# A change to a kernel

A Trainium2 kernel in Tile for eight cores. Each change is traced through the code before it is run; then its result is given, and at the end why.

## The inputs

From the reference program:

~~~python
kernel_name = 'mk_metaformer_d1_conv_nchw128_r2_b13d08'
~~~

The reference program's inputs, by name, type and shape, before any split over the cores:

~~~text
x: bfloat16 [4, 64, 128, 128]
L0_conv_Wq: bfloat16 [64, 64]
L0_conv_bq: bfloat16 [64]
L0_conv_Wkv: bfloat16 [64, 128]
L0_conv_bkv: bfloat16 [128]
L0_conv_rel_bias: bfloat16 [225, 4]
L0_conv_Wproj: bfloat16 [64, 64]
L0_conv_bproj: bfloat16 [64]
L0_ffn_router_w: bfloat16 [64, 8]
L0_ffn_router_b: bfloat16 [8]
L0_ffn_expert_w: bfloat16 [8, 64, 64]
L0_ffn_expert_b: bfloat16 [8, 64]
~~~

## The kernel

This version passes the check below.

~~~python
import numpy as np
import concourse.bass as bass
import concourse.tile as tile
from concourse import mybir
from concourse.libnrt import PhysicalAddress, get_dma_mask_from_physical
DT = mybir.dt
BF, F32 = DT.bfloat16, DT.float32
ALU = mybir.AluOpType
ACTF = mybir.ActivationFunctionType
AX = mybir.AxisListType
ENG = mybir.EngineType
def input_shard_spec():
    return {"x": (("core_a", "core_b"), None, None, None)}
def _core(arm, rank):
    base = int(arm) % 128
    base -= base % 8
    for pnc in range(8):
        pa = PhysicalAddress.from_phys(base + pnc, node_id=arm.node_id_4)
        if pa.to_logical() % 8 == rank:
            return base + pnc, pa
    raise AssertionError
def _count(src, dst):
    return bin(get_dma_mask_from_physical(src, dst)).count("1")
def kernel(tc, ins, outs):
    nc = tc.nc
    T, V, S, G, Y = nc.tensor, nc.vector, nc.scalar, nc.gpsimd, nc.sync
    out = outs[0]
    x = ins["x"][0]
    Wq, Wkv, bq, bkv = ins["L0_conv_Wq"], ins["L0_conv_Wkv"], ins["L0_conv_bq"], ins["L0_conv_bkv"]
    relb, Wp, bp = ins["L0_conv_rel_bias"], ins["L0_conv_Wproj"], ins["L0_conv_bproj"]
    rw, rb, ew, eb = (ins["L0_ffn_router_w"], ins["L0_ffn_router_b"],
                      ins["L0_ffn_expert_w"], ins["L0_ffn_expert_b"])
    PIECES = [[(0, 1)], [(0, 1)], [(0, 1)], [(0,), (1,)]]
    recv = [[nc.dram_tensor(f"recv{k}_{j}", [3, 64, len(gs), 16, 128], BF) for j, gs in enumerate(PIECES[k])]
            for k in range(2)]
    gdram = [nc.dram_tensor(f"gd{k}", [16, 1024], BF) for k in range(2)]
    allrecv = [r for p in recv for r in p]
    nq = sum(map(len, PIECES))
    from contextlib import ExitStack, nullcontext
    es = ExitStack()
    with es:
        cst = es.enter_context(tc.sbuf_pool(name="cst", bufs=1))
        big = es.enter_context(tc.sbuf_pool(name="big", bufs=1))
        wk = es.enter_context(tc.sbuf_pool(name="wk", bufs=2))
        pS = es.enter_context(tc.psum_pool(name="pS", bufs=2))
        pX = es.enter_context(tc.psum_pool(name="pX", bufs=1))
        pR = es.enter_context(tc.psum_pool(name="pR", bufs=1))
        pB = es.enter_context(tc.psum_pool(name="pB", bufs=2))
        pF = es.enter_context(tc.psum_pool(name="pF", bufs=2))
        oms = [big.tile([128, 2, 512], BF, name=f"om{k}") for k in range(4)]
        rcs = [big.tile([128, 3, 2, 1024], BF, name=f"rc{k}") for k in (2, 3)]
        cc = es.enter_context(tc.collective(replica_groups=[list(range(8))],
                                            shared_outs=[r[:] for r in allrecv] + [t[:] for t in oms + rcs], sems=2 * nq))
        S.preload_act_table_set("natural_log_exp_and_others")
        zz = cst.tile([128, 512], BF, name="zz")
        V.memset(zz[:], 0.0)
        def warm(n, ins=None):
            wt = pX.tile([128, 512], F32, name="wt", tag="X")
            with (tc.issue_after(ins) if ins is not None else nullcontext()):
              for _ in range(n):
                T.matmul(wt[:], zz[:, 0:128], zz[:], start=True, stop=True, skip_group_check=True)
        warm(10)
        def ctile(shape, dt, name):
            return cst.tile(shape, dt, name=name)
        pid = Y.partition_id()
        hf = pid % 2
        xt = big.tile([128, 32, 128], BF, name="xt")
        xv = x.rearrange("c (a h) w -> a c h w", a=2)
        for q in range(4):
            Y.dma_start(out=xt[:, q * 8:q * 8 + 8, :].rearrange("p h w -> p (h w)"),
                        in_=xv[:, :, bass.ds(hf * 32 + q * 8, 8), :].rearrange("a c h w -> a c (h w)"))
        Wall = ctile([64, 268], BF, "Wall")
        R15 = ctile([8, 15, 8, 4], BF, "R15")
        We2 = ctile([128, 8, 64], BF, "We2")
        bsel = ctile([16, 2, 64], BF, "bsel")
        rbb = ctile([128, 8], BF, "rbb")
        S.dma_start(out=Wall[:, 0:64], in_=Wq[:, :])
        S.dma_start(out=Wall[:, 64:192], in_=Wkv[:, :])
        S.dma_start(out=Wall[:, 192:193], in_=bq[:].unsqueeze(1))
        S.dma_start(out=R15[:].rearrange("p y x h -> p y (x h)"),
                    in_=bass.AP(relb, 0, [[4, 8], [60, 15], [1, 32]]))
        xr = big.tile([128, 4, 2, 8, 64], BF, name="xr")
        def load_xr(k):
            for s in range(2):
                for g in range(2):
                    r0 = 64 * g + 16 * k + 8 * s
                    Y.dma_start(out=xr[s * 64:s * 64 + 64, k, g],
                                in_=x[:, r0:r0 + 8, bass.ds(hf * 64, 64)])
        load_xr(0)
        idf = ctile([128, 128], F32, "idf")
        G.memset(idf[:], 0.0)
        G.affine_select(out=idf[:], in_=idf[:], pattern=[[-1, 128]], compare_op=ALU.not_equal,
                        fill=1.0, base=0, channel_multiplier=1)
        G.dma_start(out=Wall[:, 193:257], in_=Wp[:, :])
        G.dma_start(out=Wall[:, 257:265], in_=rw[:, :])
        G.dma_start(out=Wall[:, 265:266], in_=bp[:].unsqueeze(1))
        G.dma_start(out=Wall[:, 266:267], in_=bkv[64:128].unsqueeze(1))
        eps1 = ctile([128, 1], F32, "eps1")
        eps2 = ctile([128, 1], F32, "eps2")
        V.memset(eps1[:], 1e-6)
        V.memset(eps2[:], 1e-5)
        bo = ctile([128, 128], F32, "bo")
        V.memset(bo[:], 0.0)
        V.memset(bo[0:64, 0:64], 1.0 / 64)
        V.memset(bo[64:128, 64:128], 1.0 / 64)
        Cbd = ctile([128, 128], BF, "Cbd")
        V.tensor_tensor(out=Cbd[:], in0=idf[:], in1=bo[:], op=ALU.subtract)
        M2 = ctile([128, 2, 64], BF, "M2")
        m2t = ctile([128, 64], F32, "m2t")
        V.tensor_tensor(out=m2t[:], in0=idf[:, 0:64], in1=idf[:, 64:128], op=ALU.add)
        V.tensor_scalar(out=M2[:], in0=m2t[:].unsqueeze(1).to_broadcast([128, 2, 64]),
                        scalar1=1.0 / 64, scalar2=None, op0=ALU.mult)
        idb = ctile([128, 128], BF, "idb")
        V.tensor_copy(idb[:], idf[:])
        id2 = ctile([128, 2, 64], BF, "id2")
        V.tensor_copy(id2[:], m2t[:].unsqueeze(1).to_broadcast([128, 2, 64]))
        idh = ctile([128, 128], BF, "idh")
        V.tensor_scalar(out=idh[:], in0=id2[:].rearrange("p a c -> p (a c)"), scalar1=0.5, scalar2=None, op0=ALU.mult)
        PX = ctile([64, 4, 2, 16], BF, "PX")
        V.tensor_copy(PX[:], idf[0:64, 0:64].rearrange("p (h d) -> p h d", h=4).unsqueeze(2)
                      .to_broadcast([64, 4, 2, 16]))
        mk8 = ctile([128, 8], F32, "mk8")
        V.tensor_reduce(out=mk8[:], in_=idf[:].rearrange("p (q d) -> p q d", d=16), op=ALU.add, axis=AX.X)
        hm = ctile([128, 4], F32, "hm")
        V.tensor_tensor(out=hm[:], in0=mk8[:, 0:4], in1=mk8[:, 4:8], op=ALU.add)
        V.tensor_scalar(out=hm[:], in0=hm[:], scalar1=0.25, scalar2=None, op0=ALU.mult)
        sm = ctile([128, 2], F32, "sm")
        V.tensor_reduce(out=sm[:], in_=mk8[:].rearrange("p (h s) -> p s h", s=2), op=ALU.add, axis=AX.X)
        Wr = ctile([128, 192], BF, "Wr")
        rw2 = ctile([128, 2, 8], BF, "rw2")
        ones_s = ctile([128, 2], BF, "ones_s")
        onesd = ctile([128, 2, 16], BF, "onesd")
        for t in (rw2, ones_s, onesd):
            V.memset(t[:], 0.0)
        Vbs = [ctile([128, 2, 8, 4, 2, 16], BF, f"Vb{i}") for i in range(2)]
        Esel = ctile([8, 8, 2, 64], BF, "Esel")
        V.memset(Esel[:], 0.0)
        G.affine_select(out=Esel[:], in_=Esel[:], pattern=[[8, 8], [0, 2], [1, 64]], compare_op=ALU.not_equal,
                        fill=1.0, base=-63, channel_multiplier=1)
        V.memset(bsel[:], 0.0)
        for t in Vbs:
            V.memset(t[:], 0.0)
        for i in range(2):
            p = slice(64 * i, 64 * i + 64)
            V.memset(ones_s[p, i:i + 1], 1.0 / 64)
            V.memset(onesd[p, i, :], 1.0)
        for i in range(2):
            p = slice(64 * i, 64 * i + 64)
            G.dma_start(out=We2[p], in_=ew[:, :, :].rearrange("e d c -> d e c"))
            G.dma_start(out=bsel[8 * i:8 * i + 8, i, :], in_=eb[:, :])
        G.dma_start(out=rbb[:], in_=rb[:].unsqueeze(0).to_broadcast([128, 8]))
        for k in range(1, 4):
            load_xr(k)
        def derived_qkv():
            pw = pR.tile([128, 193], F32, name="pw", tag="R")
            T.matmul(pw[:], id2[0:64].rearrange("p a c -> p (a c)"), Wall[:, 0:193], start=True, stop=True)
            V.tensor_copy(Wr[:], pw[:, 0:192])
            V.tensor_copy(bqf[:], pw[:, 192:193])
        def derived_bias():
            pbT = pR.tile([128, 8, 8, 4], F32, name="pbT", tag="R")
            for ym in range(8):
                T.matmul(pbT[:].rearrange("p y x h -> p (y x h)"), Esel[:, ym].rearrange("p a m -> p (a m)"),
                         R15[:, ym:ym + 8].rearrange("p y x h -> p (y x h)"), start=(ym == 0), stop=(ym == 7))
            for i in range(2):
                V.tensor_copy(bT[:, i].rearrange("p h n -> p n h"), pbT[:].rearrange("p y x h -> p (y x) h"))
        bqf = ctile([128, 1], F32, "bqf")
        bpc = ctile([128, 1], F32, "bpc")
        bT = ctile([128, 2, 4, 64], BF, "bT")
        WpX = ctile([128, 64], BF, "WpX")
        bvc = ctile([128, 1], BF, "bvc")
        WpS = ctile([128, 2, 64], BF, "WpS")
        WpC = ctile([128, 2, 64], BF, "WpC")
        mrow = ctile([128, 1], F32, "mrow")
        WpCx = ctile([128, 64], F32, "WpCx")
        bpf = ctile([128, 1], F32, "bpf")
        bpb = ctile([128, 1], BF, "bpb")
        bpcf = ctile([128, 1], F32, "bpcf")
        rwh = ctile([128, 16], BF, "rwh")
        rwl = ctile([128, 16], BF, "rwl")
        WpT = ctile([128, 128], BF, "WpT")
        rwo = ctile([128, 16], BF, "rwo")
        lgh = ctile([1, 2, 8, 8], BF, "lgh")
        lgl = ctile([1, 2, 8, 8], BF, "lgl")
        one1 = ctile([1, 128], BF, "one1")
        V.memset(one1[:], 1.0)
        WpSf = WpS[:].rearrange("p s c -> p (s c)")
        WpCf = WpC[:].rearrange("p s c -> p (s c)")
        def moe1():
            p1 = pR.tile([128, 80], F32, name="p1", tag="R")
            PXf = PX[:].rearrange("p h s d -> p (h s d)")
            T.matmul(p1[:, 0:64], PXf, Wall[:, 193:257], start=True, stop=True)
            T.matmul(p1[:, 64:65], PXf, Wall[:, 266:267], start=True, stop=True)
            T.matmul(p1[:, 65:74], id2[0:64].rearrange("p a c -> p (a c)"), Wall[:, 257:266], start=True, stop=True)
            V.tensor_copy(WpX[:], p1[:, 0:64])
            for s in range(2):
                V.tensor_scalar(out=WpS[:, s, :], in0=WpX[:], scalar1=sm[:, s:s + 1], scalar2=None, op0=ALU.mult)
            V.tensor_copy(bvc[:], p1[:, 64:65])
            V.tensor_copy(bpc[:], p1[:, 73:74])
            for i in range(2):
                p = slice(64 * i, 64 * i + 64)
                V.tensor_copy(rw2[p, i, :], p1[p, 65:73])
            V.tensor_reduce(out=mrow[:], in_=WpX[:], op=ALU.add, axis=AX.X)
            V.tensor_scalar(out=mrow[:], in0=mrow[:], scalar1=1.0 / 64, scalar2=None, op0=ALU.mult)
            V.tensor_scalar(out=WpCx[:], in0=WpX[:], scalar1=mrow[:, 0:1], scalar2=None, op0=ALU.subtract)
            for s in range(2):
                V.tensor_scalar(out=WpC[:, s, :], in0=WpCx[:], scalar1=sm[:, s:s + 1], scalar2=None, op0=ALU.mult)
        def moe2():
            p2 = pR.tile([128, 145], F32, name="p2", tag="R")
            T.matmul(p2[:, 128:144], Cbd[:], rw2[:].rearrange("p s e -> p (s e)"), start=True, stop=True)
            T.matmul(p2[:, 144:145], WpSf, bvc[:], start=True, stop=True)
            T.matmul(p2[:, 0:128], WpSf, idb[:], start=True, stop=True)
            V.tensor_copy(rwh[:], p2[:, 128:144])
            V.tensor_tensor(out=rwl[:], in0=p2[:, 128:144], in1=rwh[:], op=ALU.subtract)
            V.tensor_tensor(out=bpf[:], in0=p2[:, 144:145], in1=bpc[:], op=ALU.add)
            V.tensor_copy(bpb[:], bpf[:])
            V.tensor_copy(WpT[:], p2[:, 0:128])
        def moe3():
            p3 = pR.tile([128, 33], F32, name="p3", tag="R")
            T.matmul(p3[:, 0:1], Cbd[:], bpb[:], start=True, stop=True)
            T.matmul(p3[:, 1:17], WpT[:], rwh[:], start=True, stop=True)
            T.matmul(p3[:, 17:33], bpb[:].to_broadcast([128, 128]), rwh[:], start=True, stop=True)
            V.tensor_copy(bpcf[:], p3[:, 0:1])
            V.tensor_copy(rwo[:], p3[:, 1:17])
            lrow = p3[0:1, 17:33].rearrange("p (s e) -> p s e", s=2).unsqueeze(2).to_broadcast([1, 2, 8, 8])
            V.tensor_copy(lgh[:], lrow)
            V.tensor_tensor(out=lgl[:], in0=lrow, in1=lgh[:], op=ALU.subtract)
        xh = big.tile([128, 8, 8, 64], BF, name="xh")
        Cv = Cbd[:].rearrange("p (a c) -> p a c", a=2)
        for j in range(4):
            xcs = [(pF if j % 2 else pS).tile([128, 8, 2, 32], F32, name=f"xc{b}", tag="F" if j % 2 else "S") for b in range(2)]
            for b in range(2):
                for i in range(4):
                    for wv in range(2):
                        for g in range(2):
                            xlast = T.matmul(xcs[b][64 * g:64 * g + 64, i * 2 + wv].rearrange("p a c -> p (a c)"),
                                     xt[:, (2 * j + b) * 4 + i, wv * 64:wv * 64 + 64],
                                     Cv[:, :, 32 * g:32 * g + 32], start=True, stop=True).ins
            sq = wk.tile([128, 32, 32], BF, name="sq", tag="sq2")
            for b in range(2):
                S.activation(sq[:, 16 * b:16 * b + 16], xcs[b][:].rearrange("p m a c -> p (m a) c"), ACTF.Square)
            if j == 2:
                derived_qkv()
            if j == 3:
                with tc.issue_after(xhl):
                    derived_bias()
            vs = pB.tile([128, 32], F32, name="vs", tag="B")
            warm(3, xlast)
            for c in range(32):
                vlast = T.matmul(vs[:], M2[:].rearrange("p a c -> p (a c)"), sq[:, :, c],
                         start=(c == 0), stop=(c == 31))
            rs = wk.tile([128, 32], F32, name="rs")
            S.activation(rs[:], vs[:], ACTF.Ln, bias=eps1[:, 0:1])
            S.activation(rs[:], rs[:], ACTF.Exp, scale=-0.5)
            for b in range(2):
                for a in range(2):
                    xhl = V.tensor_tensor(
                        out=xh[:, 2 * j + b].rearrange("p hb (c4 a m) -> p (hb c4) a m", c4=4, a=2)[:, :, a, :],
                        in0=xcs[b][:].rearrange("p m a c -> p c a m")[:, :, a, :],
                        in1=rs[:].rearrange("p (b m a) -> p b a m", b=2, m=8)[:, b, a, :].unsqueeze(1).to_broadcast([128, 32, 8]),
                        op=ALU.mult).ins
        C = [dict() for _ in range(4)]
        def Q(k):
            c = C[k]
            xk = xh[:, :, 2 * k:2 * k + 2, :]
            c["Qb"] = Qb = wk.tile([128, 4, 2, 4, 2, 64], BF, name="Qb")
            pq = proj(k, 0, "pq")
            for g in range(2):
                qs = wk.tile([128, 512], BF, name="qs")
                S.activation(qs[:], pq[g][:], ACTF.Identity, bias=bqf[:, 0:1])
                for h in range(4):
                    V.tensor_scalar(out=Qb[:, h, g].rearrange("p a s n -> p (a s n)"), in0=qs[:],
                                    scalar1=hm[:, h:h + 1], scalar2=None, op0=ALU.mult)
        def proj(k, c0, name):
            xk = xh[:, :, 2 * k:2 * k + 2, :]
            ps = [pB.tile([128, 512], F32, name=name, tag="B") for _ in range(2)]
            for c in range(2):
                for g in range(2):
                    C[k]["pl"] = T.matmul(ps[g][64 * c:64 * c + 64], Wr[64 * g:64 * g + 64, c0:c0 + 64],
                             xk[64 * g:64 * g + 64, 4 * c:4 * c + 4], start=True, stop=True).ins
            return ps
        def K(k):
            C[k]["Ks"] = Ks = wk.tile([128, 2, 4, 2, 64], BF, name="Ks")
            pk = proj(k, 64, "pk")
            for g in range(2):
                C[k]["ki"] = V.tensor_copy(Ks[:, g].rearrange("p a s n -> p (a s n)"), pk[g][:]).ins
        def VV(k):
            xk = xh[:, :, 2 * k:2 * k + 2, :]
            Vb = Vbs[k % 2]
            for g in range(2):
                pv = pF.tile([128, 8, 64], F32, name="pv", tag="F")
                for wb in range(8):
                    C[k]["pl"] = T.matmul(pv[:, wb], xk[64 * g:64 * g + 64, wb].rearrange("p s n -> p (s n)"),
                             Wr[64 * g:64 * g + 64, 128:192], start=True, stop=True).ins
                vsb = wk.tile([128, 8, 64], BF, name="vsb")
                S.activation(vsb[:], pv[:], ACTF.Copy)
                for s in range(2):
                    G.tensor_copy(Vb[64 * s:64 * s + 64, g, :, :, s, :].rearrange("p w h d -> p (w h) d"),
                                  vsb[64 * s:64 * s + 64].rearrange("p w (h d) -> p (w h) d", h=4))
        def SC(k, u):
            c_ = C[k]
            if u == 0:
                c_["PT"] = wk.tile([128, 2, 8, 4, 64], BF, name="PT")
            Ks, Qb, PT = c_["Ks"], c_["Qb"], c_["PT"]
            g, a0 = u // 2, u % 2 * 2
            ps = [pS.tile([128, 2, 4, 64], F32, name=f"ps{c}", tag="S") for c in range(2)]
            for c in range(2):
                r = slice(64 * c, 64 * c + 64)
                if c == 0:
                    T.matmul(ps[c][:].rearrange("p a h n -> p (a h n)"), zz[:, 0:128], zz[:], start=True, stop=True,
                             skip_group_check=True)
                T.matmul(ps[c][:].rearrange("p a h n -> p (a h n)"), idh[:],
                         bT[:].rearrange("p a h n -> p (a h n)"), start=True, stop=False, skip_group_check=True)
                for a in range(2):
                    for s in range(2):
                        T.matmul(ps[c][64 * s:64 * s + 64, a],
                                 Ks[r, g, a0 + a, s, :], Qb[r, :, g, a0 + a, s, :],
                                 start=False, stop=True, skip_group_check=True)
                S.activation(PT[:, g, 4 * c + a0:4 * c + a0 + 2].rearrange("p a h n -> p (a h n)"),
                             ps[c][:].rearrange("p a h n -> p (a h n)"), ACTF.Exp)
        def ND(k, g):
            c_ = C[k]
            if g == 0:
                c_["o"] = wk.tile([128, 2, 8, 64], BF, name="o", bufs=3)
            PT, Vb, o = c_["PT"], Vbs[k % 2], c_["o"]
            den = pB.tile([128, 8, 8, 8], F32, name="den", tag="B")
            num = pB.tile([128, 8, 8, 8], F32, name="num", tag="B")
            for h in range(4):
                hr = slice(32 * h, 32 * h + 32)
                T.matmul(den[hr].rearrange("p i a j -> p (i a j)"), onesd[:].rearrange("p s d -> p (s d)"),
                         PT[:, g, :, h, :].rearrange("p a (i j) -> p i a j", i=8),
                         start=True, stop=True, tile_position=(0, 32 * h))
            for wb in range(8):
                for h in range(4):
                    hr = slice(32 * h, 32 * h + 32)
                    T.matmul(num[hr, :, wb, :], Vb[:, g, wb, h].rearrange("p s d -> p (s d)"),
                             PT[:, g, wb, h, :], start=True, stop=True, tile_position=(0, 32 * h))
            dn = wk.tile([128, 512], F32, name="dn")
            S.activation(dn[:], den[:].rearrange("p i a j -> p (i a j)"), ACTF.Ln)
            S.activation(dn[:], dn[:], ACTF.Exp, scale=-1.0)
            c_["oi", g] = V.tensor_tensor(out=o[:, g].rearrange("p i w -> p (i w)"),
                            in0=num[:].rearrange("p i a j -> p (i a j)"), in1=dn[:], op=ALU.mult).ins
        def new_x(k):
            c_ = C[k]
            c_["of"] = of = c_["o"][:].rearrange("p g i w -> p (g i w)")
            c_["x2c"] = x2c = wk.tile([128, 1024], BF, name="x2c", bufs=3)
            c_["sq2"] = sq2 = wk.tile([128, 1024], BF, name="sq2")
        def X(k, ss=(0, 1)):
            c_ = C[k]
            if ss[0] == 1:
                of, x2c, sq2 = c_["of"], c_["x2c"], c_["sq2"]
            else:
                new_x(k)
                of, x2c, sq2 = c_["of"], c_["x2c"], c_["sq2"]
            for s in ss:
                px = pX.tile([128, 512], F32, name="px", tag="X")
                r = slice(64 * s, 64 * s + 64)
                for g in range(2):
                    T.matmul(px[64 * g:64 * g + 64], Cbd[r, r], xr[r, k, g].rearrange("p i w -> p (i w)"),
                             start=True, stop=False, skip_group_check=True)
                for g in range(2):
                    T.matmul(px[64 * g:64 * g + 64], WpC[:, s, :], of[:, 512 * g:512 * g + 512],
                             start=False, stop=True, skip_group_check=True)
                c = slice(512 * s, 512 * s + 512)
                S.activation(x2c[:, c], px[:], ACTF.Identity, bias=bpcf[:, 0:1])
                if k < 2:
                    G.tensor_tensor(out=sq2[:, c], in0=x2c[:, c], in1=x2c[:, c], op=ALU.mult)
                else:
                    S.activation(sq2[:, c], px[:], ACTF.Square, bias=bpcf[:, 0:1])
        def bc(t):
            return t[:].unsqueeze(2).to_broadcast([128, 16, 8])
        def L(k):
            c_ = C[k]
            of, sq2 = c_["of"], c_["sq2"]
            xrk = xr[:, k].rearrange("p g i w -> p (g i w)")
            c_["lg"] = lg = pR.tile([128, 18, 8], F32, name="lg", tag="R")
            vr = lg[:, 16:18].rearrange("p a b -> p (a b)")
            lgv = lg[:, 0:16].rearrange("p (s t g) e -> p s t g e", s=2, t=4)
            lgf = lg[:, 0:16].rearrange("p q e -> p (q e)")
            T.matmul(lgf, one1[:], lgh[:].rearrange("p s q e -> p (s q e)"), start=True, stop=False, skip_group_check=True)
            T.matmul(lgf, one1[:], lgl[:].rearrange("p s q e -> p (s q e)"), start=False, stop=False, skip_group_check=True)
            for g in range(2):
                for t in range(4):
                    c = slice(512 * g + 128 * t, 512 * g + 128 * t + 128)
                    lt = lgv[:, :, t, g, :]
                    T.matmul(lt, xrk[:, c], rwh[:], start=False, stop=False, skip_group_check=True)
                    T.matmul(lt, xrk[:, c], rwl[:], start=False, stop=False, skip_group_check=True)
                    T.matmul(lt, of[:, c], rwo[:], start=False, stop=True, skip_group_check=True)
            for t in range(8):
                T.matmul(vr[:, 2 * t:2 * t + 2], sq2[:, 128 * t:128 * t + 128], ones_s[:], start=True, stop=True,
                         skip_group_check=True)
        def R(k):
            R1(k)
            R2(k)
        def R1(k):
            c_ = C[k]
            lg = c_["lg"]
            vr = lg[:, 16:18].rearrange("p a b -> p (a b)")
            rs2 = wk.tile([128, 16], F32, name="rs2")
            S.activation(rs2[:], vr, ACTF.Ln, bias=eps2[:, 0:1])
            S.activation(rs2[:], rs2[:], ACTF.Exp, scale=-0.5)
            l1 = wk.tile([128, 16, 8], F32, name="l1")
            l2 = wk.tile([128, 16, 8], F32, name="l2")
            ex = wk.tile([128, 16, 8], F32, name="ex")
            m1 = wk.tile([128, 16], F32, name="m1")
            m2 = wk.tile([128, 16], F32, name="m2")
            dd = wk.tile([128, 16], F32, name="dd")
            dr = wk.tile([128, 16], F32, name="dr")
            c_["gg"] = gg = wk.tile([128, 8, 2, 16], BF, name="gg")
            V.tensor_tensor(out=l1[:], in0=lg[:, 0:16], in1=bc(rs2), op=ALU.mult)
            V.tensor_tensor(out=l1[:], in0=l1[:], in1=rbb[:].unsqueeze(1).to_broadcast([128, 16, 8]), op=ALU.add)
            V.tensor_reduce(out=m1[:], in_=l1[:], op=ALU.max, axis=AX.X)
            V.tensor_tensor(out=l1[:], in0=l1[:], in1=bc(m1), op=ALU.subtract)
            S.activation(ex[:], l1[:], ACTF.Exp)
            c_["r"] = l1, l2, ex, m2, dd, dr, rs2, gg
        def R2(k):
            c_ = C[k]
            l1, l2, ex, m2, dd, dr, rs2, gg = c_["r"]
            V.scalar_tensor_tensor(out=l2[:], in0=l1[:], scalar=0.0, in1=ex[:], op0=ALU.is_lt, op1=ALU.mult)
            V.tensor_reduce(out=m2[:], in_=l2[:], op=ALU.max, axis=AX.X)
            V.tensor_tensor(out=l2[:], in0=ex[:], in1=bc(m2), op=ALU.is_ge)
            V.tensor_tensor(out=l2[:], in0=l2[:], in1=ex[:], op=ALU.mult)
            V.tensor_reduce(out=dd[:], in_=l2[:], op=ALU.add, axis=AX.X)
            V.reciprocal(dd[:], dd[:])
            c_["dri"] = V.tensor_tensor(out=dr[:], in0=dd[:], in1=rs2[:], op=ALU.mult).ins
            def ggk(i):
                return gg[:, :, i].rearrange("p q (g e) -> p q g e", g=2)
            def bq8(t):
                return t[:].rearrange("p (q g) -> p q g", g=2).unsqueeze(3).to_broadcast([128, 8, 2, 8])
            l2v = l2[:].rearrange("p (q g) e -> p q g e", g=2)
            (G if k < 2 else V).tensor_tensor(out=ggk(0), in0=l2v, in1=bq8(dd), op=ALU.mult)
            V.tensor_tensor(out=ggk(1), in0=l2v, in1=bq8(dr), op=ALU.mult)
        def P(k):
            gg = C[k]["gg"]
            nr = 32 if k < 2 else 16
            ptg = pR.tile([nr, 1024], BF, name="ptg", tag="R")
            for t in range(8):
                T.transpose(ptg[:, 128 * t:128 * t + 128], gg[:, t].rearrange("p a q -> p (a q)")[:, 0:nr], idb[:])
            C[k]["gT"] = gT = wk.tile([nr, 1024], BF, name="gT", bufs=3)
            C[k]["gTi"] = V.tensor_copy(gT[:], ptg[:]).ins
            if k < 2:
                Y.dma_start(out=gdram[k][:], in_=gT[16:32, :])
                C[k]["GB"] = GB = wk.tile([128, 8, 1024], BF, name="GB")
                for e in range(0, 8, 2):
                    Y.dma_start(out=GB[:, e:e + 2].rearrange("p e f -> p (e f)"),
                                in_=bass.AP(gdram[k], e * 1024, [[8 * 1024, 2], [0, 64], [1, 2048]]))
        def F(k):
            c_ = C[k]
            of = c_["of"]
            c_["fins"] = fins = [pB.tile([128, 512], F32, name=f"fin{g}", tag="B") if k == 2 else
                                 pF.tile([128, 512], F32, name=f"fin{g}", tag="F") for g in range(2)]
            for g in range(2):
                T.matmul(fins[g][:], WpSf, of[:, 512 * g:512 * g + 512], start=True, stop=False, skip_group_check=True)
                T.matmul(fins[g][:], idb[:], xr[:, k, g].rearrange("p i w -> p (i w)"), start=False, stop=False,
                         skip_group_check=True)
        def FB(k):
            fins, gT = C[k]["fins"], C[k]["gT"]
            for g in range(2):
                for s in range(2):
                    T.matmul(fins[g][64 * s:64 * s + 64], bsel[:, g, :], gT[0:16, 512 * s:512 * s + 512],
                             start=False, stop=False, skip_group_check=True)
        def Ea(k, e, pool):
            c_ = C[k]
            gg, x2c = c_["gg"], c_["x2c"]
            if pool == "D":
                gB = c_["GB"][:, e]
            else:
                gBt = {"S": pS, "B": pB, "X": pX, "R": pR}[pool].tile([128, 1024], BF, name="gB", tag=pool)
                gB = gBt[:]
                for t in range(8):
                    for g in range(2):
                        T.transpose(gBt[64 * g:64 * g + 64, 128 * t:128 * t + 128],
                                    gg[:, t, 1, 8 * g + e:8 * g + e + 1].to_broadcast([128, 64]), idb[:])
            c_["xg", e] = xg = wk.tile([128, 1024], BF, name="xg", bufs=8)
            with nullcontext():
                c_["xgi", e] = V.tensor_tensor(out=xg[:], in0=gB, in1=x2c[:], op=ALU.mult).ins
        def Eb(k, e):
            c_ = C[k]
            fins, xg = c_["fins"], c_["xg", e]
            for s in range(2):
                for g in range(2):
                    T.matmul(fins[g][64 * s:64 * s + 64], We2[64 * g:64 * g + 64, e],
                             xg[64 * g:64 * g + 64, 512 * s:512 * s + 512],
                             start=False, stop=(e == 7), skip_group_check=True)
        def O(k):
            xrk = xr[:, k].rearrange("p g i w -> p (g i w)")
            fins = C[k]["fins"]
            mg = wk.tile([128, 2, 8, 2, 64], BF, name="mg")
            ot = wk.tile([128, 2, 512], BF, name="ot")
            for g in range(2):
                S.activation(ot[:, g], fins[g][:], ACTF.Identity, bias=bpf[:, 0:1])
                S.activation(mg[:, g, :, 0, :], fins[g][:].rearrange("p (i w) -> p i w", w=64), ACTF.Identity,
                             bias=bpf[:, 0:1])
            for j, gs in enumerate(PIECES[k]):
                g0, g1 = gs[0], gs[0] + len(gs)
                q = sum(map(len, PIECES[:k])) + j
                sa, sb = cc.sems[2 * q], cc.sems[2 * q + 1]
                om = oms[k]
                if k < 2:
                    got = recv[k][j][:]
                    slots = [got[b].rearrange("c g (s i) w -> s c g (i w)", s=2) for b in range(3)]
                else:
                    got = rcs[k - 2][:, :, g0:g1]
                    slots = [rcs[k - 2][:, b, g0:g1] for b in range(3)]
                for arm in tc.SwitchCoreId([ENG.Pool, ENG.SP], n=128):
                    rank = arm.logical % 8
                    me = int(arm) % 128
                    if rank % 2:
                        to, pa = _core(arm, rank - 1)
                        cc.remote_dma(om[:, g0:g1], ot[:, g0:g1], remote_sem=sa, pid=pa.pnc, routing_id=pa.rid,
                                      dma_engine_mask=get_dma_mask_from_physical(me, to))
                        continue
                    if rank == 0:
                        cc.wait_entry_barrier(synchronizes=[got, om[:, g0:g1]])
                    cc.wait_inc(sa, _count(_core(arm, rank + 1)[0], me), acquire=[om[:, g0:g1]])
                    for g in range(g0, g1):
                        G.tensor_copy(mg[:, g, :, 1, :], om[:, g].rearrange("p (i w) -> p i w", w=64))
                    if rank:
                        to, pa = _core(arm, 0)
                        cc.remote_dma(slots[rank // 2 - 1],
                                      mg[:, g0:g1].rearrange("p g i a w -> p g (i a w)"), remote_sem=sb,
                                      pid=pa.pnc, routing_id=pa.rid,
                                      dma_engine_mask=get_dma_mask_from_physical(me, to))
                        continue
                    o0 = out[:, :, :, :].rearrange("b c (g kk s i) w -> b s c kk g (i w)", g=2, kk=4, s=2)
                    for s in range(2):
                        own = Y.dma_start(out=o0[0, s, :, k, g0:g1],
                                          in_=mg[64 * s:64 * s + 64, g0:g1].rearrange("p g i a w -> p g (i a w)"))
                    cc.wait_inc(sb, sum(_count(_core(arm, r)[0], me) for r in (2, 4, 6)), acquire=[got])
                    if k < 2:
                        oo = out[:, :, :, :].rearrange("b c (g kk r) w -> b c g kk (r w)", g=2, kk=4)
                        Y.dma_start(out=oo[1:4, :, g0:g1, k].rearrange("b c g f -> (b c) g f"),
                                    in_=got.rearrange("b c g r w -> (b c) g (r w)"))
                        continue
                    for g in range(g0, g1):
                        for s in range(2):
                            Y.dma_start(out=o0[1:4, s, :, k, g].rearrange("b c f -> c b f"),
                                        in_=rcs[k - 2][64 * s:64 * s + 64, :, g])
        def EA(k, es, pools):
            for j, e in enumerate(es):
                Ea(k, e, pools[j % len(pools)])
        def EB(k, es):
            for e in es:
                Eb(k, e)
            if es[-1] == 7:
                O(k)
        def E(k, es, pools):
            for j, e in enumerate(es):
                Ea(k, e, pools[j % len(pools)])
                if e > 0:
                    Eb(k, e - 1)
            if es[-1] == 7:
                Eb(k, 7)
                O(k)
        def behind(ins):
            return tc.issue_after(ins) if ins is not None else nullcontext()
        warm(2, vlast.ins)
        Q(0)
        warm(2, C[0]['pl'])
        K(0)
        warm(3, C[0]['pl'])
        VV(0)
        warm(8, C[0]['pl'])
        with tc.manual_schedule(engines={ENG.PE}):
            for i in range(4):
                last = i == 3
                SC(i, 0)
                if i == 0:
                    moe1()
                if i >= 1:
                    ND(i - 1, 1)
                if not last:
                    VV(i + 1)
                SC(i, 1)
                if i == 0:
                    moe2()
                if not last:
                    Q(i + 1)
                if i >= 1:
                    X(i - 1, (0,))
                if i >= 2:
                    P(i - 2)
                SC(i, 2)
                if i >= 1:
                    X(i - 1, (1,))
                ND(i, 0)
                if last:
                    F(0)
                    FB(0)
                if last:
                    break
                SC(i, 3)
                K(i + 1)
                if i == 0:
                    moe3()
                if i >= 1:
                    L(i - 1)
                    R(i - 1)
        with tc.manual_schedule(engines={ENG.PE, ENG.DVE}):
            SC(3, 3)
            L(2)
            with behind(C[1]["gTi"]):
                EA(0, list(range(8)), "D")
            R1(2)
            ND(3, 1)
            R2(2)
            EB(0, list(range(8)))
            X(3, (0,))
            F(1)
            FB(1)
            X(3, (1,))
            P(2)
            EA(1, list(range(8)), "D")
            EA(2, [0, 1], "S")
            L(3)
            R1(3)
            EB(1, list(range(8)))
            F(2)
            FB(2)
            R2(3)
            EA(2, [2, 3], "SX")
            EB(2, [0, 1])
            EA(2, [4, 5], "SX")
            EB(2, [2, 3])
            P(3)
            EA(2, [6, 7], "SX")
            EB(2, [4, 5])
            EA(3, [0, 1], "SX")
            EB(2, [6, 7])
            F(3)
            FB(3)
            for e in range(0, 6, 2):
                EA(3, [e + 2, e + 3], "SX")
                EB(3, [e, e + 1])
            EB(3, [6, 7])
~~~

## The check

Each version is built for the chip and then run in the instruction-level simulator with its race detector on. The run must end, and the outputs must be finite and agree with the reference within bounds. A version can fail by a data race, a semaphore race, a deadlock, NaN or inf, wrong values, a read of memory that it has not written, or a refusal by the build. The simulator fills memory that was never written with NaN and refuses most reads of bytes that still belong to an earlier tile. Tile gives a tile its slot at its first write; tiles of one tag take their slots in the order in which the code first writes them, while other ready work may be reordered; a deadlock over slots is found when the kernel is built.

## Change 1, to the kernel above

~~~diff
--- before.py
+++ after.py
@@ -10,7 +10,7 @@
 AX = mybir.AxisListType
 ENG = mybir.EngineType
 def input_shard_spec():
-    return {"x": (("core_a", "core_b"), None, None, None)}
+    return {}
 def _core(arm, rank):
     base = int(arm) % 128
     base -= base % 8
@@ -21,11 +21,12 @@
     raise AssertionError
 def _count(src, dst):
     return bin(get_dma_mask_from_physical(src, dst)).count("1")
+GLIM = 1600.0
 def kernel(tc, ins, outs):
     nc = tc.nc
     T, V, S, G, Y = nc.tensor, nc.vector, nc.scalar, nc.gpsimd, nc.sync
     out = outs[0]
-    x = ins["x"][0]
+    xa = ins["x"].rearrange("b c h w -> (b c) h w")
     Wq, Wkv, bq, bkv = ins["L0_conv_Wq"], ins["L0_conv_Wkv"], ins["L0_conv_bq"], ins["L0_conv_bkv"]
     relb, Wp, bp = ins["L0_conv_rel_bias"], ins["L0_conv_Wproj"], ins["L0_conv_bproj"]
     rw, rb, ew, eb = (ins["L0_ffn_router_w"], ins["L0_ffn_router_b"],
@@ -37,9 +38,13 @@
     allrecv = [r for p in recv for r in p]
     nq = sum(map(len, PIECES))
     from contextlib import ExitStack, nullcontext
-    es = ExitStack()
-    with es:
-        cst = es.enter_context(tc.sbuf_pool(name="cst", bufs=1))
+    cst_, es = ExitStack(), ExitStack()
+    with cst_:
+      cst = cst_.enter_context(tc.sbuf_pool(name="cst", bufs=1))
+      flags = cst.tile([1, 8], F32, name="flags")
+      flag = cst.tile([1, 1], F32, name="flag")
+      flagi = cst.tile([1, 1], DT.int32, name="flagi")
+      with es:
         big = es.enter_context(tc.sbuf_pool(name="big", bufs=1))
         wk = es.enter_context(tc.sbuf_pool(name="wk", bufs=2))
         pS = es.enter_context(tc.psum_pool(name="pS", bufs=2))
@@ -50,7 +55,7 @@
         oms = [big.tile([128, 2, 512], BF, name=f"om{k}") for k in range(4)]
         rcs = [big.tile([128, 3, 2, 1024], BF, name=f"rc{k}") for k in (2, 3)]
         cc = es.enter_context(tc.collective(replica_groups=[list(range(8))],
-                                            shared_outs=[r[:] for r in allrecv] + [t[:] for t in oms + rcs], sems=2 * nq))
+                                            shared_outs=[r[:] for r in allrecv] + [t[:] for t in oms + rcs] + [flags[:]], sems=2 * nq + 1))
         S.preload_act_table_set("natural_log_exp_and_others")
         zz = cst.tile([128, 512], BF, name="zz")
         V.memset(zz[:], 0.0)
@@ -64,11 +69,12 @@
             return cst.tile(shape, dt, name=name)
         pid = Y.partition_id()
         hf = pid % 2
-        xt = big.tile([128, 32, 128], BF, name="xt")
-        xv = x.rearrange("c (a h) w -> a c h w", a=2)
+        xt = wk.tile([128, 32, 128], BF, name="xt", tag="GB")
+        mine = bass.ds(pid // 2 * 64, 64)
+        xv = xa.rearrange("c (a h) w -> a c h w", a=2)
         for q in range(4):
             Y.dma_start(out=xt[:, q * 8:q * 8 + 8, :].rearrange("p h w -> p (h w)"),
-                        in_=xv[:, :, bass.ds(hf * 32 + q * 8, 8), :].rearrange("a c h w -> a c (h w)"))
+                        in_=xv[:, mine, bass.ds(hf * 32 + q * 8, 8), :].rearrange("a c h w -> a c (h w)"))
         Wall = ctile([64, 268], BF, "Wall")
         R15 = ctile([8, 15, 8, 4], BF, "R15")
         We2 = ctile([128, 8, 64], BF, "We2")
@@ -85,7 +91,7 @@
                 for g in range(2):
                     r0 = 64 * g + 16 * k + 8 * s
                     Y.dma_start(out=xr[s * 64:s * 64 + 64, k, g],
-                                in_=x[:, r0:r0 + 8, bass.ds(hf * 64, 64)])
+                                in_=xa[mine, r0:r0 + 8, bass.ds(hf * 64, 64)])
         load_xr(0)
         idf = ctile([128, 128], F32, "idf")
         G.memset(idf[:], 0.0)
@@ -183,6 +189,8 @@
         lgl = ctile([1, 2, 8, 8], BF, "lgl")
         one1 = ctile([1, 128], BF, "one1")
         V.memset(one1[:], 1.0)
+        onec = ctile([128, 1], BF, "onec")
+        V.memset(onec[:], 1.0)
         WpSf = WpS[:].rearrange("p s c -> p (s c)")
         WpCf = WpC[:].rearrange("p s c -> p (s c)")
         def moe1():
@@ -317,6 +325,8 @@
                                  start=False, stop=True, skip_group_check=True)
                 S.activation(PT[:, g, 4 * c + a0:4 * c + a0 + 2].rearrange("p a h n -> p (a h n)"),
                              ps[c][:].rearrange("p a h n -> p (a h n)"), ACTF.Exp)
+        gsum = cst.tile([128, 512], F32, name="gsum")
+        G.memset(gsum[:], 0.0)
         def ND(k, g):
             c_ = C[k]
             if g == 0:
@@ -336,9 +346,13 @@
                              PT[:, g, wb, h, :], start=True, stop=True, tile_position=(0, 32 * h))
             dn = wk.tile([128, 512], F32, name="dn")
             S.activation(dn[:], den[:].rearrange("p i a j -> p (i a j)"), ACTF.Ln)
-            S.activation(dn[:], dn[:], ACTF.Exp, scale=-1.0)
+            dq = wk.tile([128, 512], BF, name="dq", bufs=1)
+            G.tensor_tensor(out=dq[:], in0=dn[:], in1=dn[:], op=ALU.mult)
+            G.tensor_tensor(out=gsum[:], in0=gsum[:], in1=dq[:], op=ALU.add)
+            rd = wk.tile([128, 512], F32, name="rd")
+            S.activation(rd[:], dn[:], ACTF.Exp, scale=-1.0)
             c_["oi", g] = V.tensor_tensor(out=o[:, g].rearrange("p i w -> p (i w)"),
-                            in0=num[:].rearrange("p i a j -> p (i a j)"), in1=dn[:], op=ALU.mult).ins
+                            in0=num[:].rearrange("p i a j -> p (i a j)"), in1=rd[:], op=ALU.mult).ins
         def new_x(k):
             c_ = C[k]
             c_["of"] = of = c_["o"][:].rearrange("p g i w -> p (g i w)")
@@ -535,6 +549,22 @@
                         for s in range(2):
                             Y.dma_start(out=o0[1:4, s, :, k, g].rearrange("b c f -> c b f"),
                                         in_=rcs[k - 2][64 * s:64 * s + 64, :, g])
+        def guard():
+            ok = wk.tile([128, 512], BF, name="ok", tag="dq", bufs=1)
+            okc = cst.tile([128, 1], F32, name="okc")
+            okb = cst.tile([128, 1], BF, name="okb")
+            V.tensor_scalar(out=ok[:], in0=gsum[:], scalar1=GLIM, scalar2=None, op0=ALU.is_lt)
+            V.tensor_reduce(out=okc[:], in_=ok[:], op=ALU.min, axis=AX.X)
+            V.tensor_copy(okb[:], okc[:])
+            pg = pX.tile([1, 1], F32, name="pg", tag="X")
+            T.matmul(pg[:], okb[:], onec[:], start=True, stop=True)
+            V.tensor_scalar(out=flag[:], in0=pg[:], scalar1=-1.0, scalar2=128.0, op0=ALU.mult, op1=ALU.add)
+            cc.remote_dma_broadcast_einops(flags[:].rearrange("p (r f) -> p r f", f=1), flag[:],
+                                           remote_sem=cc.sems[2 * nq], repeat="R p f -> S p R f")
+            cc.wait_inc(cc.sems[2 * nq], 16, acquire=[flags[:]])
+            for n in (4, 2, 1):
+                G.tensor_tensor(out=flags[:, 0:n], in0=flags[:, 0:n], in1=flags[:, n:2 * n], op=ALU.add)
+            G.tensor_copy(flagi[:], flags[:, 0:1])
         def EA(k, es, pools):
             for j, e in enumerate(es):
                 Ea(k, e, pools[j % len(pools)])
@@ -619,6 +649,7 @@
             R2(3)
             EA(2, [2, 3], "SX")
             EB(2, [0, 1])
+            guard()
             EA(2, [4, 5], "SX")
             EB(2, [2, 3])
             P(3)
@@ -632,3 +663,156 @@
                 EA(3, [e + 2, e + 3], "SX")
                 EB(3, [e, e + 1])
             EB(3, [6, 7])
+      bad = nc.values_load(flagi[0:1, 0:1], min_val=0, max_val=1024)
+      with tc.If(bad > 0), ExitStack() as fes:
+        fb = fes.enter_context(tc.sbuf_pool(name="fb", bufs=1))
+        pA = fes.enter_context(tc.psum_pool(name="pA", bufs=1))
+        R64 = slice(0, 64)
+        def halves(dst, lhsT, rhs):
+            for i in range(2):
+                c = slice(512 * i, 512 * i + 512)
+                T.matmul(dst[:, c], lhsT, rhs[:, c], start=True, stop=True)
+        def A(name, shape=(64, 1024)):
+            return pA.tile(list(shape), F32, name=name, tag="A")
+        Cf = fb.tile([64, 64], F32, name="Cf")
+        V.tensor_tensor(out=Cf[:], in0=idf[R64, R64], in1=bo[R64, R64], op=ALU.subtract)
+        rwf = fb.tile([64, 8], F32, name="rwf")
+        V.tensor_copy(rwf[:], Wall[:, 257:265])
+        ebb = fb.tile([128, 8, 64], BF, name="ebb")
+        Y.dma_start(out=ebb[:].rearrange("p e c -> p (e c)"),
+                    in_=eb[:, :].rearrange("e c -> (e c)").unsqueeze(0).to_broadcast([128, 512]))
+        bN = fb.tile([128, 4, 64], F32, name="bN")
+        pb = pA.tile([128, 4, 64], F32, name="pb", tag="T")
+        for h in range(4):
+            for t in range(2):
+                T.matmul(pb[64 * t:64 * t + 64, h], bT[R64, 0, h, :], idb[R64, R64], start=True, stop=True)
+        V.tensor_copy(bN[:], pb[:])
+        def rms(src, eps, n):
+            sq = fb.tile([64, 1024], F32, name="sq" + n)
+            V.tensor_tensor(out=sq[:], in0=src[:], in1=src[:], op=ALU.mult)
+            pv = A("pv" + n)
+            halves(pv, bo[R64, R64], sq[:])
+            r = fb.tile([64, 1024], F32, name="r" + n)
+            S.activation(r[:], pv[:], ACTF.Ln, bias=eps[R64, 0:1])
+            S.activation(r[:], r[:], ACTF.Exp, scale=-0.5)
+            return r
+        oa = out[:, :, :, :].rearrange("b c h w -> (b c) h w")
+        with tc.For_i(0, 4) as b:
+          with tc.For_i(0, 16) as w:
+            bs = bass.ds(b * 64, 64)
+            xt = fb.tile([64, 2, 512], BF, name="fxt")
+            xr = fb.tile([64, 128, 8], BF, name="fxr")
+            Y.dma_start(out=xt[:].rearrange("p a (h w) -> p a h w", w=128),
+                        in_=xa.rearrange("c (a h) w -> c a h w", a=2)[bs, :, bass.ds(w * 4, 4), :])
+            Y.dma_start(out=xr[:], in_=xa[bs, :, bass.ds(w * 8, 8)])
+            pc = A("pc")
+            halves(pc, Cbd[R64, R64], xt[:].rearrange("p a f -> p (a f)"))
+            xc = fb.tile([64, 1024], F32, name="fxc")
+            V.tensor_copy(xc[:], pc[:])
+            r = rms(xc, eps1, "1")
+            xn = fb.tile([64, 16, 64], BF, name="xn")
+            V.tensor_tensor(out=xn[:].rearrange("p m c -> p (m c)"), in0=xc[:], in1=r[:], op=ALU.mult)
+            pt = pA.tile([64, 16, 64], BF, name="pt", tag="T")
+            for m in range(16):
+                T.transpose(pt[:, m], xn[:, m], idb[R64, R64])
+            xh = fb.tile([64, 64, 16], BF, name="fxh")
+            V.tensor_copy(xh[:].rearrange("p c m -> p m c"), pt[:])
+            xf = xh[:].rearrange("p c m -> p (c m)")
+            pq = A("pq")
+            halves(pq, Wall[:, 0:64], xf)
+            Qm = fb.tile([64, 4, 1024], BF, name="Qm")
+            for h in range(4):
+                V.tensor_scalar(out=Qm[:, h], in0=pq[:], scalar1=bqf[R64, 0:1], scalar2=hm[R64, h:h + 1],
+                                op0=ALU.add, op1=ALU.mult)
+            pk = A("pk")
+            halves(pk, Wall[:, 64:128], xf)
+            Ks = fb.tile([64, 1024], BF, name="fKs")
+            V.tensor_copy(Ks[:], pk[:])
+            pv = A("pvv", (64, 16, 64))
+            for i in range(16):
+                T.matmul(pv[:, i], xf[:, 64 * i:64 * i + 64], Wall[:, 128:192], start=True, stop=True)
+            Vs = fb.tile([64, 16, 64], BF, name="fVs")
+            V.tensor_copy(Vs[:], pv[:])
+            ps = pA.tile([128, 8, 4, 64], F32, name="ps", tag="S")
+            for p in range(8):
+                for t in range(2):
+                    for h in range(4):
+                        c = slice(64 * (2 * p + t), 64 * (2 * p + t) + 64)
+                        T.matmul(ps[64 * t:64 * t + 64, p, h], Qm[:, h, c], Ks[:, c], start=True, stop=True)
+            sb = fb.tile([128, 8, 4, 64], F32, name="sb")
+            V.tensor_tensor(out=sb[:], in0=ps[:], in1=bN[:].unsqueeze(1).to_broadcast([128, 8, 4, 64]), op=ALU.add)
+            sv = sb[:].rearrange("p a h m -> p (a h) m")
+            mx = fb.tile([128, 32], F32, name="mx")
+            V.tensor_reduce(out=mx[:], in_=sv, op=ALU.max, axis=AX.X)
+            V.tensor_tensor(out=sv, in0=sv, in1=mx[:].unsqueeze(2).to_broadcast([128, 32, 64]), op=ALU.subtract)
+            S.activation(sv, sv, ACTF.Exp)
+            V.tensor_reduce(out=mx[:], in_=sv, op=ALU.add, axis=AX.X)
+            V.reciprocal(mx[:], mx[:])
+            pr = fb.tile([128, 32, 64], BF, name="pr")
+            V.tensor_tensor(out=pr[:], in0=sv, in1=mx[:].unsqueeze(2).to_broadcast([128, 32, 64]), op=ALU.mult)
+            pT = pA.tile([64, 32, 128], BF, name="pT", tag="S")
+            for q in range(32):
+                T.transpose(pT[:, q], pr[:, q], idb[:])
+            PT = fb.tile([64, 32, 128], BF, name="fPT")
+            V.tensor_copy(PT[:], pT[:])
+            po = pA.tile([128, 8, 64], F32, name="po", tag="T")
+            for p in range(8):
+                for t in range(2):
+                    for h in range(4):
+                        T.matmul(po[64 * t:64 * t + 64, p, 16 * h:16 * h + 16], PT[:, 4 * p + h, 64 * t:64 * t + 64],
+                                 Vs[:, 2 * p + t, 16 * h:16 * h + 16], start=True, stop=True)
+            os_ = fb.tile([128, 8, 64], BF, name="os")
+            V.tensor_copy(os_[:], po[:])
+            poT = pA.tile([64, 8, 128], BF, name="poT", tag="T")
+            for p in range(8):
+                T.transpose(poT[:, p], os_[:, p], idb[:])
+            oT = fb.tile([64, 1024], BF, name="oT")
+            V.tensor_copy(oT[:], poT[:].rearrange("p a n -> p (a n)"))
+            py = A("py")
+            halves(py, Wall[:, 193:257], oT[:])
+            x1 = fb.tile([64, 1024], F32, name="fx1")
+            V.scalar_tensor_tensor(out=x1[:], in0=py[:], scalar=bpf[R64, 0:1], in1=xr[:].rearrange("p h j -> p (h j)"),
+                                   op0=ALU.add, op1=ALU.add)
+            pm = A("pm")
+            halves(pm, Cf[:], x1[:])
+            x2 = fb.tile([64, 1024], F32, name="fx2")
+            V.tensor_copy(x2[:], pm[:])
+            r2 = rms(x2, eps2, "2")
+            V.tensor_tensor(out=x2[:], in0=x2[:], in1=r2[:], op=ALU.mult)
+            x2b = fb.tile([64, 1024], BF, name="fx2b")
+            V.tensor_copy(x2b[:], x2[:])
+            pl = pA.tile([128, 8, 8], F32, name="fpl", tag="T")
+            for t in range(8):
+                T.matmul(pl[:, t], x2[:, 128 * t:128 * t + 128], rwf[:], start=True, stop=True)
+            l1 = fb.tile([128, 8, 8], F32, name="fl1")
+            l2 = fb.tile([128, 8, 8], F32, name="fl2")
+            ex = fb.tile([128, 8, 8], F32, name="fex")
+            m1 = fb.tile([128, 8], F32, name="fm1")
+            def b8(t):
+                return t[:].unsqueeze(2).to_broadcast([128, 8, 8])
+            V.tensor_tensor(out=l1[:], in0=pl[:], in1=rbb[:].unsqueeze(1).to_broadcast([128, 8, 8]), op=ALU.add)
+            V.tensor_reduce(out=m1[:], in_=l1[:], op=ALU.max, axis=AX.X)
+            V.tensor_tensor(out=l1[:], in0=l1[:], in1=b8(m1), op=ALU.subtract)
+            S.activation(ex[:], l1[:], ACTF.Exp)
+            V.scalar_tensor_tensor(out=l2[:], in0=l1[:], scalar=0.0, in1=ex[:], op0=ALU.is_lt, op1=ALU.mult)
+            V.tensor_reduce(out=m1[:], in_=l2[:], op=ALU.max, axis=AX.X)
+            V.tensor_tensor(out=l2[:], in0=ex[:], in1=b8(m1), op=ALU.is_ge)
+            V.tensor_tensor(out=l2[:], in0=l2[:], in1=ex[:], op=ALU.mult)
+            V.tensor_reduce(out=m1[:], in_=l2[:], op=ALU.add, axis=AX.X)
+            V.reciprocal(m1[:], m1[:])
+            V.tensor_tensor(out=l2[:], in0=l2[:], in1=b8(m1), op=ALU.mult)
+            ys = fb.tile([128, 8, 64], F32, name="ys")
+            zs = fb.tile([128, 8, 64], F32, name="zs")
+            for t in range(8):
+                pz = pA.tile([128, 8, 64], F32, name="pz", tag="Z")
+                T.matmul(pz[:].rearrange("p e c -> p (e c)"), x2b[:, 128 * t:128 * t + 128],
+                         We2[R64].rearrange("p e c -> p (e c)"), start=True, stop=True)
+                V.tensor_tensor(out=zs[:], in0=pz[:], in1=ebb[:], op=ALU.add)
+                V.tensor_tensor(out=zs[:], in0=zs[:], in1=l2[:, t].unsqueeze(2).to_broadcast([128, 8, 64]), op=ALU.mult)
+                V.tensor_reduce(out=ys[:, t], in_=zs[:].rearrange("p e c -> p c e"), op=ALU.add, axis=AX.X)
+            pf = A("pf")
+            for t in range(8):
+                T.transpose(pf[:, 128 * t:128 * t + 128], ys[:, t], idf[:])
+            yo = fb.tile([64, 128, 8], BF, name="yo")
+            V.tensor_tensor(out=yo[:].rearrange("p h j -> p (h j)"), in0=x1[:], in1=pf[:], op=ALU.add)
+            Y.dma_start(out=oa[bs, :, bass.ds(w * 8, 8)], in_=yo[:])
~~~

### Trace

1. Hunks in order.
 - The input spec becomes `{}`, and `xa` is `x` with batch and channel merged.
 - `flags` [1,8], `flag` and `flagi` go into `cst`, now an outer pool. The other pools sit in an inner stack. `flags` joins `shared_outs`, and one semaphore is added.
 - `xt` moves from `big` to `wk` tag "GB". Loads use `mine`.
 - `onec` and `gsum` are added. `ND` gains `dq` (bufs=1) and `rd`, and two Pool operations.
 - `guard()` uses tag "dq", PSUM tag "X", `sems[2*nq]` and a broadcast. It is called after `EB(2, [0, 1])`.
 - After the inner stack closes come a register load and a `tc.If` with its own pools and two loops.

2. Does the full input still give each core its own data? The old spec split the batch over core_a and core_b. `mine = bass.ds(pid // 2 * 64, 64)` gives rows 0..63 for cores 0 and 1, 64..127 for 2 and 3, and 192..255 for 6 and 7, which is the end of 4*64 rows. `hf = pid % 2` still picks the half. The output side uses `slots[rank // 2 - 1]`, so ranks 2, 4, 6 carry batches 1, 2, 3. The two mappings agree.

3. Does `xt` in tag "GB" collide with `GB`? `xt` takes 32*128*2 = 8192 bytes in a slot of 8*1024*2 = 16384. With bufs=2, first writes go `xt`, `GB` of k=0, `GB` of k=1. The k=0 tile takes the second slot; the k=1 tile takes the first after the last `T.matmul(... xt[...])` at j=3. Those matmuls come before the scheduled blocks and depend on no `GB`, so no cycle forms.

4. SBUF growth: 8192 bytes leave `big`. In come `gsum` 2048, `dq` 1024 once and `rd` 2*2048 = 4096, which is 7168, plus tiny tiles that may be padded. Net growth is about nil.

5. The `ND` change. `dn` is written by Ln, then read by Pool and by the second activation, which now writes `rd`. The multiply reads `rd[:]`, written just above it. `gsum` is zeroed before any `ND`. Pool reads only SBUF, and both operations stay on the same partitions. Tile orders the in-place add, and `dq` with one buffer waits for the previous add. Can that wait block anything circularly? The add depends only on `dq` and `gsum`, so it drains.

6. Slot order in `guard`. `ok` shares "dq" with bufs=1; its first write follows all eight `dq` writes, the last in `ND(3,1)`. `V.tensor_scalar(out=ok...)` needs the complete `gsum`, hence also the final Pool add, which needs `den` from PE long before. DVE and PE are fixed here: DVE does `ok`, `okc`, `okb`, PE does the `pg` matmul, and DVE writes `flag`. PE waits on DVE `okb`, whose DVE predecessors need the transposes of `EA(2, [2, 3], "SX")`, earlier on PE. DVE then waits on `pg`, also ahead of the next PE work. `pg` takes the single "X" slot after the gB of e=3 is read by its `xg` multiply, and is released by the `flag` read before the X tile of e=5. No cycle appears.

7. Could Pool block the final add behind a cross-core wait? `O(0)` puts `cc.wait_inc(sa, ...)` on Pool. Its partner's send depends on `fins` of k=0, filled by `EB(0)`, which precedes `guard` on PE on every core. `O(1)` likewise comes from `EB(1)` before the guard. Neither needs a flag from another core, so delay is possible but a circular wait is not. At the guard each core issues its own broadcast before its own wait.

8. Operands of `guard`: `okb` [128,1] as stationary and `onec` [128,1] as moving, both bf16, give [1,1] in PSUM fp32. The Trainium skill states that a matmul computes `lhsT.T @ rhs`, so `pg` is the number of good partitions. `flag` is -pg+128, 0 when all pass. Both vector inputs are legal, with one PSUM tensor. The min goes to an fp32 `okc`, so no low-precision sum arises.

9. Value of the flag. If the 64 exponentials of a denominator are near one, Ln is near 4.16, squared near 17.3, and eight `ND` calls sum to about 138, far below 1600. bf16 rounding is negligible. The flag should be 0 on ordinary inputs.

10. Does the count 16 match the broadcast? The body of `remote_dma_broadcast_einops` is left out. Eight ranks each posting two engine increments to each destination would make 16, and nothing printed contradicts that. The semaphore index is 2*nq = 2*5 = 10 of 11, and is used once. The eight columns are one per source by `(r f)` with f=1. Pool reads `flags` only after `acquire=[flags[:]]`. The reduction runs n=4: 0..3 plus 4..7; n=2; n=1, all in bounds, with dependencies ordered by Tile. Is an entry barrier missing? Ranks 2, 4, 6 receive into `om` with only a `wait_inc` too, but that alone does not settle it; how the helper handles entry is not printed.

11. After the inner stack closes: `flagi`, `flags`, `idf`, `bo`, `Wall`, `bT`, `We2`, `rbb`, `bpf`, `hm`, `eps1` all come from `cst`, still open. The maximum is 8*128 = 1024, matching `max_val=1024`.

12. The fallback must build even if not taken. PSUM: tag "A" is 64x1024 fp32, 4 KiB, 2 banks; "T" at most 2 KiB, 1 bank; "S" is 8*4*64*4 = 8 KiB, 4 banks, and `pT` 32*128*2 = 8 KiB; "Z" 1 bank. The total is exactly 8 banks, with the earlier PSUM pools closed. Each matmul output stays within one bank: `halves` writes 512 fp32. Order within "A": `pc`, `pv1`, `pq`, `pk`, `pvv`, `py`, `pm`, `pv2`, `pf`, each copied out before the next. In "T", `po` is copied to `os_` before `poT`. No slot cycle.

13. Fallback operands. Transposes keep dtype: `pt`, `pT`, `poT` bf16 with `idb`, `pf` fp32 with `idf`. Operands start at partition 0, and outputs at 0 or 64. `py` plus `xr` has one PSUM input; so do `ps` plus `bN` and `pf` plus `x1`. SBUF there is mainly 8 KiB, 4 KiB and 2 KiB tiles, well under 100 KiB, after `big` and `wk` are gone. Loop indices: b*64 up to 192+64 = 256; w*4+4 = 64; w*8+8 = 128. Rebinding `xt`, `xr`, `xh` in Python comes after every closure that reads them has run.

14. Weighing. No certain fault was found. The riskiest new access is the remote write of `flags`, closed by `cc.wait_inc(cc.sems[2 * nq], 16, acquire=[flags[:]])`, subject to the unseen helper's count. The second risk is a builder limit in the conditional block. The forecast is a pass; if not, a semaphore count mismatch or a build refusal would be the likely way.

Verdict before the run: it passes the check (chance of passing: 75 in 100).

### Result

The version passed the check.

## Why change 1 passed

A near version deadlocked:

~~~text
concourse.bass_interp.DeadlockException: Deadlock detected!
Tile xg_2275 (needed by I-2276, InstTensorTensor from kernel.py::489) is waiting for a slot of tag 'xg' (without tag= or offset=, a tile's tag is its name) of pool 'wk' (bufs=8); all of that tag's slots are held by xg_2242, xg_2244, xg_2246, xg_2248, xg_2250, xg_2252, xg_2254, xg_2256.
If the tiles on a line above must be live at the same time, raise bufs= for their tag or give some of them another tag.
Core 0, ins I-2295, InstTensorTensor from kernel.py::489 deadlocked waiting for instruction I-2276, InstTensorTensor from kernel.py::489 to start in instruction I-2295
[cut]
~~~

From that version to this one:

~~~diff
--- before.py
+++ after.py
@@ -642,5 +642,4 @@
             EA(1, list(range(8)), "D")
             EA(2, [0, 1], "S")
-            guard()
             L(3)
             R1(3)
@@ -651,4 +650,5 @@
             EA(2, [2, 3], "SX")
             EB(2, [0, 1])
+            guard()
             EA(2, [4, 5], "SX")
             EB(2, [2, 3])
~~~

The riskiest place is where `guard()` stands in the block scheduled by hand for `ENG.PE` and `ENG.DVE`. Its `T.matmul(pg[:], okb[:], ...)` makes PE wait for DVE, so nothing earlier in DVE's order may need PE work that comes later.

`xg` has `bufs=8`. `EA(1, list(range(8)), "D")` fills all eight slots, and only the matmuls of `EB(1, list(range(8)))` free them. `EA(2, [0, 1], "S")` is ahead of `EB(1)`, so DVE stops at its first `xg` write until PE reaches `EB(1)`. This is harmless as long as PE needs nothing queued behind that write; the printed `L(3)` does not.

The near version called `guard()` between `EA(2, [0, 1], "S")` and `L(3)`. PE then waited at `pg` for `okb`, `okb` stood behind the `xg` write on DVE, and that write waited for `EB(1)` behind `pg`. The message names `xg_2275` waiting for tag `xg` with all eight slots held. The holders are likely the `EA(1)` tiles, `xg_2275` likely that of `EA(2, [0, 1], "S")`.

In the passing order `EB(1)` and `EB(2, [0, 1])` precede `guard()`, so the slots that the preceding `EA` calls need come from earlier PE work. The rule comes from the code's order and the message.

On a chip. No chip run of this version is shown, and a pass in the simulator leaves that open.

The trace in hindsight. The forecast was right, but no step tested the risk that the near version hit. Step 6 came closest: it traced `dq`, tag "X" and DVE's wait on the transposes of `EA(2, [2, 3], "SX")`, and left out the eight `xg` slots freed by `EB(1)`.

Step 7 is false in "`O(0)` puts `cc.wait_inc(sa, ...)` on Pool": by default that call executes nothing and holds no engine. This core's later accesses to the acquired buffer wait, such as the `G.tensor_copy` that reads `om`.

Step 10 guessed the count from an unseen helper. This `repeat=` broadcast into the tile `flags` is a push of 2 from each of eight senders, so 16 is right, and the pass settles its entry-barrier doubt for the simulator. The fallback is built but not run if the flag is 0, as step 9 estimates, and the pass then leaves its values untested.

To carry over. When a PE to DVE round trip is inserted into a block whose PE and DVE orders are fixed, check that no tile slot which earlier DVE writes wait for needs PE work placed after the insertion to be freed.
